# A change to a kernel

A Trainium2 kernel in raw Bass. Each change is traced through the code before it is run; then its result is given, and at the end why.

## The inputs

From the reference program:

~~~python
kernel_name = 'mk_early_fusion_d2_tok_img768_r4_2fb372'
~~~

The reference program's inputs, by name, type and shape:

~~~text
x: float32 [32, 96, 96, 3]
txt: float32 [32, 77, 192]
L0_tok_gamma: float32 [3840]
L0_tok_beta: float32 [3840]
L0_tok_W: float32 [3840, 192]
L0_tok_b: float32 [192]
L0_attn_w_qkv: float32 [576, 192]
L0_attn_w_proj: float32 [192, 192]
L0_attn_b_proj: float32 [192]
L0_ffn_v_w: float32 [192]
L0_ffn_v_b: float32 []
L0_ffn_gate_w: float32 [192, 8]
L0_ffn_gate_b: float32 [8]
L0_ffn_w1: float32 [8, 192, 768]
L0_ffn_b1: float32 [8, 768]
L0_ffn_w2: float32 [8, 768, 192]
L0_ffn_b2: float32 [8, 192]
L0_ffn_out_w: float32 [2, 192]
L0_ffn_out_b: float32 [192]
L0_ffn_bk_scale: float32 [192]
L1_attn_w_qkv: float32 [576, 192]
L1_attn_w_proj: float32 [192, 192]
L1_attn_b_proj: float32 [192]
L1_ffn_Wr: float32 [192, 8]
L1_ffn_W1: float32 [8, 192, 768]
L1_ffn_b1: float32 [8, 768]
L1_ffn_W2: float32 [8, 768, 192]
L1_ffn_b2: float32 [8, 192]
~~~

## The kernel

This version passes the check below. Parts that the changes do not touch are left out, as marked.

~~~python
from contextlib import ExitStack
import concourse.bass as bass
from concourse import mybir
F32 = mybir.dt.float32
F32R = mybir.dt.float32r
BF16 = mybir.dt.bfloat16
I32 = mybir.dt.int32
U32 = mybir.dt.uint32
ALU = mybir.AluOpType
ACT = mybir.ActivationFunctionType
AX = mybir.AxisListType
P = 128
S = 32
PATCH, CH, SHIFTS = 16, 3, 5
NPATCH = 36
NTXT = 77
T = NPATCH + NTXT
N = S * T
D = 192
HD = D // 2
HEADS, DH = 12, 16
G, R = 3, 4
E, F = 8, 768
FC = F // P
NF = PATCH * PATCH * SHIFTS * CH
NPIX = PATCH * PATCH * CH + 4 * PATCH * CH
KP = 120
NK = NPIX // KP
NTOK = S * NPATCH // P
TILES = 2 * N // P + E
ROW = 208
EPS_TOK, EPS = 1e-3, 1e-5
V_MAX, FEAT_MAX = 3.0, 10.0
UNUSED = 8192
C_EYE, C_TRI, C_ONE, C_IOTA, C_REV = 0, 128, 256, 384, 512
C_P1 = 640
C_IOT = C_P1 + 1
C_IOB = C_IOT + TILES
C_KEY = C_IOB + S
C_CEIL = C_KEY + E
NCEIL = N // P + 1
C_RST = C_CEIL + NCEIL
C_ALT = C_RST + E * S
C_NHALF = C_ALT + T
C_SEL = C_NHALF + S
C_END = C_SEL + S
FEAT_OPS = 13
CHAIN_PER_TILE = 2
CHAIN_TILES = (T - 1) // CHAIN_PER_TILE
class Idx:
    def __init__(self, m, c, U):
        self.m, self.c, self.U = m, c, U
    def __add__(self, o):
        return Idx(self.m, self.c + o, self.U)
    @property
    def val(self):
        return self.c if isinstance(self.m, int) and self.m == 0 else self.U * self.m + self.c
    @property
    def par(self):
        return self.c % self.U
    @property
    def turn(self):
        q = self.c // self.U
        return q if isinstance(self.m, int) and self.m == 0 else self.m + q
    def live(self, n):
        return not (isinstance(self.m, int) and self.m == 0) or 0 <= self.c < n
    def first(self, n):
        return isinstance(self.m, int) and self.m == 0 and self.c < n
def steps(eng, body, first, last, whole, U):
    lo = -(-whole[0] // U)
    hi = max(lo, (whole[1] + 1) // U)
    for k in range(first, lo * U):
        body(Idx(0, k, U))
    if hi > lo:
        with eng.Fori(lo, hi) as m:
            for u in range(U):
                body(Idx(m, u, U))
    for k in range(hi * U, last + 1):
        body(Idx(0, k, U))
def fusion_kernel(nc, ins, out):
    with ExitStack() as ctx:
        def sb(name, shape, dt=F32):
            return ctx.enter_context(nc.sbuf_tensor(name, shape, dt))
        def dram(name, shape, dt=F32):
            return nc.dram_tensor(name, shape, dt, kind="Internal").ap()
        sems = {}
        def sem(name):
            if name not in sems:
                sems[name] = ctx.enter_context(nc.semaphore(name))
            return sems[name]
# ... lines 91 to 94 left out
        ps = ctx.enter_context(nc.psum_tensor("ps", [P, 8, 512], F32))
# ... lines 96 to 113 left out
        def load(q, dst, src, s, n=16):
            q.dma_start(dst, src).then_inc(sem(s), n)
        UT = 3
        with ExitStack() as early:
            def tb(name, shape, dt=F32):
                return early.enter_context(nc.sbuf_tensor(name, shape, dt))
# ... lines 120 to 132 left out
        H = sb("H", [T, S * D])
        UA = 4
        bst = [sb(f"bst{i}", [T, 6]) for i in range(2)]
        bs2 = [sb(f"bs2{i}", [T, 6]) for i in range(2)]
        mv1 = [sb(f"mv1{i}", [T, 4]) for i in range(2)]
        mv2 = [sb(f"mv2{i}", [T, 4]) for i in range(2)]
        xn = [sb(f"xn{i}", [T, D]) for i in range(2)]
        xTh = [sb(f"xTh{i}", [P, 2, 2, T], F32R) for i in range(2)]
        xTl = [sb(f"xTl{i}", [P, 2, 2, T], F32R) for i in range(2)]
        hb = [sb(f"hb{i}", [T, D]) for i in range(2)]
        h2 = [sb(f"h2{i}", [T, D]) for i in range(UA)]
        x2 = [sb(f"x2{i}", [T, ROW]) for i in range(UA)]
        x2T = [sb(f"x2T{i}", [HD + 1, 2, T]) for i in range(2)]
        psc = sb("psc", [T, D])
# ... lines 147 to 156 left out
        with ExitStack() as mid:
            def ab(name, shape, dt=F32):
                return mid.enter_context(nc.sbuf_tensor(name, shape, dt))
# ... lines 160 to 169 left out
        with ExitStack() as mid:
# ... lines 171 to 184 left out
            CK = 8
# ... lines 186 to 196 left out
        with ExitStack() as mid:
            UM = 4
# ... lines 199 to 215 left out
        with ExitStack() as mid:
# ... lines 217 to 221 left out
            ypr = ab("ypr", [T, D])
        left = dict.fromkeys("a_h2 a_x2 a_ln a_hb a_bs a_mv a_cs a_nv a_x2T a_xT a_av a_xl a_qm "
                             "a_v a_vc a_pj a_g a_gc a_xc a_oc".split(), S)
        left |= dict.fromkeys("a_mvr a_nvr a_x2c a_qc a_s a_sub".split(), 2 * S)
        left |= dict.fromkeys([f"st_{x}{p}" for x in "hx" for p in range(UA)], 16 * (S // UA))
        left |= dict(a_yp=0, r_gap=1, r_cnt=1, r_exp=1, r_l=2 * S // CK, r_h=3 * (2 * S // CK), r_oh=2 * S // CK)
        left |= dict.fromkeys("m_gi m_si m_yw m_xT m_hT m_hc m_hd m_y m_dn".split(), TILES)
        left |= dict.fromkeys("m_act m_xc m_up".split(), 2 * TILES) | {"m_sc": 16 * TILES}
        left |= {f"m_g{p}": 16 * len(range(p, TILES, UM)) for p in range(UM)}
        def seen(eng, name, L, count):
            eng.wait_ge(sem(name), count + left[name] if L else count)
        def at(tile, i, n, width=None):
            return tile[:, bass.ds(i.val * n, width or n)]
        nhalf = cst[:, C_NHALF:C_NHALF + 1]
        block = ctx.enter_context(nc.Block())
        TOK = dict(first=-2, last=NTOK - 1, whole=(UT, NTOK - 1 - 2), U=UT)
# ... lines 238 to 246 left out
            def step(k):
                i = k + 5
                if i.c >= UT and i.live(NTOK):
                    e.wait_ge(sem("tk_cen"), i.val - 2)
                    load(e, pix[i.par][:, :], ins["pixels"][bass.ds(i.val * P, P), :], f"pix_in{i.par}")
                i = k
                if i.live(NTOK):
                    e.wait_ge(sem("tk_out"), i.val + 1)
                    load(e, tok_d[bass.ds(i.val * P, P), :], tout[i.par][:, :], f"tok_st{i.par}")
# ... lines 256 to 261 left out
            def step(k):
                i = k + 2
                if i.live(NTOK):
                    mu = tmu[i.par]
                    e.wait_ge(sem("tk_var"), i.val + 1)
                    e.tensor_tensor(mu[:, 2:3], mu[:, 1:2], epst[:, 0:1], ALU.add).then_inc(sem("tk_rs"), 1)
                    e.wait_ge(sem("tk_rs"), 2 * i.val + 1)
                    e.tensor_tensor(mu[:, 3:4], mu[:, 2:3], nhalf, ALU.pow).then_inc(sem("tk_rs"), 1)
            steps(e, step, **TOK)
        def tok_vector(e):
# ... lines 272 to 274 left out
            def weights():
                e.wait_ge(sem("gam_in"), 32)
                for s in range(SHIFTS):
                    e.wait_ge(sem(f"wsh_in{s}"), 16)
                    for k in range(NK):
                        if s == 0:
                            e.tensor_scalar(weff[:, k, :], wsh[:, s, k, :], gam[:, 0, s, k:k + 1], None,
                                            ALU.mult).then_inc(sem("weff"), 1)
                        else:
                            e.wait_ge(sem("weff"), (s - 1) * NK + k + 1)
                            e.scalar_tensor_tensor(out=weff[:, k, :], in0=wsh[:, s, k, :],
# ... lines 286 to 291 left out
            def centre(i):
                mu = tmu[i.par]
                e.wait_ge(sem(f"pix_in{i.par}"), 16 * (i.turn + 1))
                if not i.first(UT):
                    e.wait_ge(sem("tk_T"), i.val - 2)
                e.tensor_tensor_reduce(cen[i.par][:, :], pix[i.par][:, :], mult[:, :], 1.0 / NF, 0.0,
                                       ALU.mult, ALU.add, mu[:, 0:1]).then_inc(sem("tk_mu"), 1)
                e.wait_ge(sem("tk_mu"), i.val + 1)
                e.tensor_scalar(cen[i.par][:, :], pix[i.par][:, :], mu[:, 0:1], None,
                                ALU.subtract).then_inc(sem("tk_cen"), 1)
            def step(k):
                i = k + 2
# ... lines 304 to 321 left out
                if i.live(NTOK):
# ... lines 323 to 327 left out
                    if not i.first(UT):
                        e.wait_ge(sem(f"tok_st{i.par}"), 16 * i.turn)
                    e.scalar_tensor_tensor(out=tout[i.par][:, :], in0=ps[:, 6, 0:D], scalar=tmu[i.par][:, 3:4],
                                           in1=tbias[:, :], op0=ALU.mult, op1=ALU.add).then_inc(sem("tk_out"), 1)
# ... lines 332 to 348 left out
        def tok_tensor(e):
            e.wait_ge(sem("consts"), 16)
            def beta():
                e.wait_ge(sem("gam_in"), 32)
                for s in range(SHIFTS):
                    e.wait_ge(sem(f"wsh_in{s}"), 16)
                    for k in range(NK):
                        mm = e.matmul(ps[0:1, 7, 0:D], gam[:, 1, s, k:k + 1], wsh[:, s, k, :],
                                      start=(s == 0 and k == 0), stop=(s == SHIFTS - 1 and k == NK - 1))
                mm.then_inc(sem("beta_w"), 1)
                e.wait_ge(sem("brow"), 1)
                e.matmul(ps[:, 7, 0:D], cst[0:1, C_ONE:C_ONE + P], brow[:, :],
                         start=True, stop=True).then_inc(sem("beta_b"), 1)
            def step(k):
# ... lines 363 to 367 left out
                        e.wait_ge(sem("tk_zd"), i.val - 1)
                    for c in range(NK):
                        mm = e.transpose(ps[0:KP, 2 * i.par + c // 4, (c % 4) * P:(c % 4 + 1) * P],
                                         cen[i.par][:, c * KP:(c + 1) * KP], eye)
                    mm.then_inc(sem("tk_T"), 1)
                i = k
                if i.live(NTOK):
                    if i.first(1):
                        beta()
                        e.wait_ge(sem("weff"), SHIFTS * NK)
                    else:
                        e.wait_ge(sem("tk_out"), i.val)
                    e.wait_ge(sem("tk_za"), i.val + 1)
                    e.wait_ge(sem("tk_zd"), i.val + 1)
                    for c in range(NK):
                        mm = e.matmul(ps[:, 6, 0:D], zT[i.par][:, c, :], weff[:, c, :],
                                      start=(c == 0), stop=(c == NK - 1))
                    mm.then_inc(sem("tk_mm"), 1)
            steps(e, step, **TOK)
        ATT = dict(first=-6, last=S, whole=(4, S - 7), U=UA)
        HALVES = (slice(0, R // 2), slice(R // 2, R))
        def att_sync(e, L):
            if L == 0:
                e.wait_ge(sem("tk_out"), NTOK)
                for p in range(UT):
                    e.wait_ge(sem(f"tok_st{p}"), 16 * (NTOK // UT))
                e.wait_ge(sem("tk_mm"), NTOK)
                Hv = H[:, :].rearrange("t (s d) -> t s d", d=D)
                load(e, Hv[0:NPATCH], tok_d.rearrange("(s t) d -> t s d", t=NPATCH), "h_in0")
                load(e, Hv[NPATCH:T], ins["txt"].rearrange("s t d -> t s d"), "h_in0")
                load(e, wqr[:, :, :, :], ins["wqk0"], "w_in0")
                load(e, wvr[:, :, :], ins["wv0"], "w_in0")
                load(e, wpr[:, :, :], ins["wpr0"], "w_in0")
                load(e, bpr[:, :], ins["bpr0"], "w_in0")
                load(e, wg[:, :, :], ins["wg0"], "w_in0")
            else:
                e.wait_ge(sem("m_sc"), 16 * TILES)
                Hv = H[:, :].rearrange("t (s d) -> t s d", d=D)
                load(e, Hv, acc_d[0].rearrange("(s t) d -> t s d", t=T), "h_in1")
                load(e, wqr[:, :, :, :], ins["wqk1"], "w_in1")
                load(e, wvr[:, :, :], ins["wv1"], "w_in1")
                load(e, wraw[:, :, :], ins["wpr1"], "w_in1")
                load(e, bpr[:, :], ins["bpr1"], "w_in1")
                load(e, wg[:, :, :], ins["wg1"], "w_in1")
                load(e, spw[:, :], ins["spec_w"], "sp_in")
                load(e, bks[:, :], ins["spec_s"], "sp_in")
                e.wait_ge(sem("feats"), FEAT_OPS)
                load(e, feat_d.rearrange("c (s t) -> s c t", t=T), feat[:, 5:8, :], "feat_st")
                e.wait_ge(sem("feat_st"), 16)
                load(e, fT[:, :], feat_d, "feat_in")
            load(e, w1[:, :, :], ins[f"w1_{L}"], f"we_in{L}")
            load(e, w2[:, :, :], ins[f"w2_{L}"], f"we_in{L}")
            load(e, b2[:, :], ins[f"b2_{L}"], f"we_in{L}")
            def step(k):
                i = k
                if i.live(S):
                    seen(e, "a_h2", L, i.val + 1)
                    load(e, acc_d[L][bass.ds(i.val * T, T), :], h2[i.par][:, :], f"st_h{i.par}")
                i = k + -1
                if i.live(S):
                    seen(e, "a_x2", L, i.val + 1)
                    load(e, rows_d[L][bass.ds(i.val * T, T), :], x2[i.par][:, :], f"st_x{i.par}")
            steps(e, step, **ATT)
        def att_pool(e, L):
            if L == 0:
                e.wait_ge(sem("tk_out"), NTOK)
                e.wait_ge(sem("tk_mm"), NTOK)
                for q in range(UT):
                    e.wait_ge(sem(f"tok_st{q}"), 16 * (NTOK // UT))
                for p in range(UA):
                    e.memset(x2[p][:, D:ROW], 0.0).then_inc(sem("x2_set"), 1)
                for p in range(2):
                    e.memset(vv[p][:, :, :], 1.0).then_inc(sem("v_set"), 1)
                e.wait_ge(sem("x2_set"), UA)
                for p in range(UA):
                    e.memset(x2[p][:, D:D + 1], 1.0).then_inc(sem("x2_set"), 1)
            else:
                e.wait_ge(sem("sp_mm"), S // 2)
                for p in range(2):
                    e.memset(vb[p][:, :, :], 0.0).then_inc(sem("vb_set"), 1)
            e.wait_ge(sem(f"w_in{L}"), 80)
            def rstd(m, mv, i):
                seen(e, m, L, i.val + 1)
                e.tensor_tensor(mv[0:T, 2:3], mv[0:T, 1:2], epst[0:T, 1:2], ALU.add).then_inc(sem(m + "r"), 1)
                seen(e, m + "r", L, 2 * i.val + 1)
                e.tensor_tensor(mv[0:T, 3:4], mv[0:T, 2:3], nhalf[0:T], ALU.pow).then_inc(sem(m + "r"), 1)
            def step(k):
                i = k + 6
                if i.live(S):
                    rstd("a_mv", mv1[i.par % 2], i)
                i = k + 1
                if i.live(S):
                    seen(e, "a_ln", L, i.val + 1)
                    if not i.first(2):
                        seen(e, "a_h2", L, i.val - 1)
                    e.tensor_tensor(hb[i.par % 2][:, :], at(H, i, D), bpr[:, :], ALU.add).then_inc(sem("a_hb"), 1)
                i = k
                if i.live(S):
                    rstd("a_nv", mv2[i.par % 2], i)
            steps(e, step, **ATT)
        def part_view(b):
            return (ps[:, 4, 0:4 * T] if b == 4 else ps[:, 5, 0:2 * T]).rearrange("p (g i t) -> p g i t", i=2, t=T)
        def qk_tile(L, j):
            if L == 0:
                return (qT, kT)[j.c % 2][j.c // 2 % 2]
            return (qTb, kTb)[j.c % 2][j.c // 2 % 2]
        def att_vector(e, L):
            if L == 0:
                e.wait_ge(sem("x2_set"), 2 * UA)
                e.wait_ge(sem("v_set"), 2)
                for p in range(2):
                    e.memset(xTh[p][HD:P, :, :, :].bitcast(F32), 0.0).then_inc(sem("xz"), 1)
                    e.memset(xTl[p][HD:P, :, :, :].bitcast(F32), 0.0).then_inc(sem("xz"), 1)
                e.wait_ge(sem("wh"), 2)
                e.tensor_tensor(wql[:, :, :, :], wqr[:, :, :, :], wqh[:, :, :, :], ALU.subtract).then_inc(sem("wl"), 1)
                e.tensor_tensor(wvl[:, :, :], wvr[:, :, :], wvh[:, :, :], ALU.subtract).then_inc(sem("wl"), 1)
            else:
                prepare_vector(e)
            e.wait_ge(sem(f"h_in{L}"), 32 if L == 0 else 16)
            def residual(k):
                i = k
                if i.live(S):
                    seen(e, "a_pj", L, i.val + 1)
                    seen(e, "a_hb", L, i.val + 1)
                    if not i.first(UA):
                        seen(e, f"st_h{i.par}", L, 16 * i.turn)
                    y = ps[0:T, 6, 0:D]
                    if L == 1:
                        e.tensor_tensor(ypr[:, :], y, psc[:, :], ALU.mult).then_inc(sem("a_yp"), 1)
                        seen(e, "a_yp", L, i.val + 1)
                        y = ypr[:, :]
                    e.tensor_tensor(h2[i.par][:, :], y, hb[i.par % 2][:, :], ALU.add).then_inc(sem("a_h2"), 1)
                    seen(e, "a_h2", L, i.val + 1)
                    e.bn_stats(bs2[i.par % 2][:, :], h2[i.par][:, :]).then_inc(sem("a_cs"), 1)
                    seen(e, "a_cs", L, i.val + 1)
            def step(k):
                i = k + 5
                if i.live(S):
                    mv = mv1[i.par % 2]
                    seen(e, "a_mvr", L, 2 * i.val + 2)
                    if not i.first(2):
                        seen(e, "a_xT", L, i.val - 1)
                    e.tensor_scalar(xn[i.par % 2][:, :], at(H, i, D), mv[:, 0:1], mv[:, 3:4],
                                    ALU.subtract, ALU.mult).then_inc(sem("a_ln"), 1)
                i = k + 6
                if i.live(S):
                    e.bn_stats(bst[i.par % 2][:, :], at(H, i, D)).then_inc(sem("a_bs"), 1)
                i = k + 1
                if i.live(S) and L == 0:
                    for h, rr in enumerate(HALVES):
                        sc = ps[0:T, rr, 0:G * T].rearrange("n r (g m) -> n r g m", g=G)
                        mx3 = mx[:, :].rearrange("n (r g) -> n r g", r=R)[:, rr, :]
                        seen(e, "a_s", L, 2 * i.val + h + 1)
                        e.tensor_reduce(mx3, sc, AX.X, ALU.max).then_inc(sem("a_mx"), 1)
                        seen(e, "a_mx", L, 2 * i.val + h + 1)
                        e.tensor_tensor(pr[:, rr, :, :], sc, mx3.unsqueeze(3).broadcast_to([T, 2, G, T]),
                                        ALU.subtract).then_inc(sem("a_sub"), 1)
                if i.live(S) and L == 1:
                    for h, rr in enumerate(HALVES):
                        seen(e, "a_s", L, 2 * i.val + h + 1)
                        e.tensor_scalar(binq[i.par % 2][:, rr, :, :], ps[0:T, rr, 0:G * T].rearrange("n r (g m) -> n r g m", g=G),
                                        0.0, None, ALU.is_gt).then_inc(sem("a_sub"), 1)
                i = k + -1
                if i.live(S):
                    mv = mv2[i.par % 2]
                    seen(e, "a_nvr", L, 2 * i.val + 2)
                    if not i.first(UA):
                        seen(e, f"st_x{i.par}", L, 16 * i.turn)
                        seen(e, "a_x2T", L, i.val - 3)
                    e.tensor_scalar(x2[i.par][:, 0:D], h2[i.par][:, :], mv[:, 0:1], mv[:, 3:4],
                                    ALU.subtract, ALU.mult).then_inc(sem("a_x2"), 1)
                if (k + 6).live(S):
                    seen(e, "a_bs", L, k.val + 7)
                i = k + 2
                if i.live(S):
                    seen(e, "a_v", L, i.val + 1)
                    if not i.first(2):
                        seen(e, "a_av", L, i.val - 1)
                    src = ps[0:T, 7, 0:D].rearrange("n (h d) -> n h d", h=HEADS)
                    if L == 0:
                        e.tensor_copy(vv[i.par % 2][:, :, 0:DH], src).then_inc(sem("a_vc"), 1)
                    else:
                        e.tensor_scalar(vb[i.par % 2][:, :, 0:DH], src, 0.0, 0.5,
                                        ALU.is_ge, ALU.subtract).then_inc(sem("a_vc"), 1)
                i = k + 6
                if i.live(S):
                    e.bn_aggr(mv1[i.par % 2][:, 0:2], bst[i.par % 2][:, :]).then_inc(sem("a_mv"), 1)
                if L == 1:
                    residual(k)
                j = k + 3
                if j.live(S) and L == 1:
                    seen(e, "a_qm", L, j.val + 1)
                    if not j.first(UA):
                        seen(e, "a_s", L, 2 * (j.val - 2))
                    for b, gs in ((4, slice(0, 2)), (5, slice(2, 3))):
                        e.tensor_scalar(qk_tile(L, j)[:, gs, :, :], part_view(b), 0.0, 0.5,
                                        ALU.is_ge, ALU.subtract).then_inc(sem("a_qc"), 1)
                if L == 1 and k.live(S):
                    e.bn_aggr(mv2[k.par % 2][:, 0:2], bs2[k.par % 2][:, :]).then_inc(sem("a_nv"), 1)
                i = k
                if i.live(S) and L == 0:
                    av = ps[0:T, 6, 0:G * P].rearrange("n (h d) -> n h d", h=HEADS)
                    seen(e, "a_aT", L, i.val + 1)
                    e.reciprocal(rs[:, :], av[:, :, DH]).then_inc(sem("a_rc"), 1)
                    seen(e, "a_rc", L, i.val + 1)
                    if not i.first(1):
                        seen(e, "a_oT", L, i.val)
                    e.tensor_tensor(on[:, :, :], av[:, :, 0:DH], rs[:, :].unsqueeze(2).broadcast_to([T, HEADS, DH]),
                                    ALU.mult).then_inc(sem("a_on"), 1)
                i = k + 1
                if i.live(S) and L == 0:
                    seen(e, "a_pt", L, 2 * i.val + 2)
                    e.tensor_copy(pT[:, 2:4, :, :], ps[0:T, 2:4, 0:G * T].rearrange("m r (g n) -> m r g n", g=G)
                                  ).then_inc(sem("a_pd"), 1)
                i = k + 5
                if i.live(S):
                    seen(e, "a_xc", L, i.val + 1)
                    pb = i.c // 2 % 2
                    e.tensor_tensor(xTl[pb][0:HD, :, i.c % 2, :], ps[0:HD, 4, 0:2 * T].rearrange("p (c t) -> p c t", c=2),
                                    xTh[pb][0:HD, :, i.c % 2, :], ALU.subtract).then_inc(sem("a_xl"), 1)
                if L == 0:
                    residual(k)
                i = k + -1
                if i.live(S):
                    seen(e, "a_g", L, i.val + 1)
                    e.tensor_copy(at(lgt, i, E + 1), ps[0:T, 7, 0:E + 1]).then_inc(sem("a_gc"), 1)
                if L == 0 and k.live(S):
                    e.bn_aggr(mv2[k.par % 2][:, 0:2], bs2[k.par % 2][:, :]).then_inc(sem("a_nv"), 1)
            steps(e, step, **ATT)
        def att_scalar(e, L):
            if L == 0:
                e.wait_ge(sem("w_in0"), 80)
                e.copy(wqh[:, :, :, :], wqr[:, :, :, :]).then_inc(sem("wh"), 1)
                e.copy(wvh[:, :, :], wvr[:, :, :]).then_inc(sem("wh"), 1)
            else:
                prepare_scalar(e)
            def step(k):
                def exp(h):
                    i = k + 1
                    if i.live(S) and L == 0:
                        seen(e, "a_sub", L, 2 * i.val + h + 1)
                        e.activation(pr[:, HALVES[h], :, :], pr[:, HALVES[h], :, :], ACT.Exp).then_inc(sem("a_e"), 1)
                exp(0)
                i = k
                if i.live(S):
                    seen(e, "a_av", L, i.val + 1)
                    if L == 0:
                        if not i.first(1):
                            seen(e, "a_aT", L, i.val)
                        e.copy(avT[:, :], ps[:, 6, 0:G * T]).then_inc(sem("a_ac"), 1)
                    else:
                        if not i.first(1):
                            seen(e, "a_pj", L, i.val)
                        e.copy(oTb[:, :, :], ps[:, 6, 0:G * T].rearrange("p (g t) -> p g t", g=G)
                               ).then_inc(sem("a_oc"), 1)
                exp(1)
                i = k + 1
                if i.live(S) and L == 0:
                    seen(e, "a_pt", L, 2 * i.val + 1)
                    e.copy(pT[:, 0:2, :, :], ps[0:T, 0:2, 0:G * T].rearrange("m r (g n) -> m r g n", g=G)
                           ).then_inc(sem("a_pa"), 1)
                j = k + 3
                if j.live(S) and L == 0:
                    seen(e, "a_qm", L, j.val + 1)
                    if not j.first(UA):
                        seen(e, "a_s", L, 2 * (j.val - 2))
                    scale = 1.0 if j.c % 2 else DH ** -0.5
                    for b, gs in ((4, slice(0, 2)), (5, slice(2, 3))):
                        e.mul(qk_tile(L, j)[:, gs, :, :], part_view(b), scale).then_inc(sem("a_qc"), 1)
                i = k + -1
                if i.live(S):
                    seen(e, "a_x2T", L, i.val + 1)
                    if not i.first(2):
                        seen(e, "a_g", L, i.val - 1)
# ... lines 642 to 645 left out
                if i.live(S):
                    seen(e, "a_xT", L, i.val + 1)
                    if not i.first(UA):
                        seen(e, "a_v", L, i.val - 2)
                    e.copy(xTh[i.c // 2 % 2][0:HD, :, i.c % 2, :], ps[0:HD, 4, 0:2 * T].rearrange("p (c t) -> p c t", c=2)
# ... lines 651 to 658 left out
        def att_tensor(e, L):
            if L == 0:
                e.wait_ge(sem("wl"), 2)
                e.wait_ge(sem("xz"), 4)
            else:
                prepare_tensor(e)
                e.wait_ge(sem("signs"), 5)
            e.wait_ge(sem(f"w_in{L}"), 80)
            dh = 32 if L == 0 else DH
            passes = ((0, 0), (0, 1), (1, 0)) if L == 0 else ((0, 0), (0, 1))
            wq_, wv_, x_ = (wqh, wql), (wvh, wvl), (xTh, xTl)
            def turn(k, h):
                i = k + 1
                if i.live(S) and L == 0:
                    seen(e, "a_e", L, 2 * i.val + h + 1)
                    for r in range(HALVES[h].start, HALVES[h].stop):
                        for g in range(G):
                            mm = e.transpose(ps[0:T, r, g * T:(g + 1) * T], pr[:, r, g, :], eye[0:T, 0:T])
                    mm.then_inc(sem("a_pt"), 1)
            def project(k):
                i = k
                if i.live(S):
                    seen(e, "a_oc", L, i.val + 1)
                    if L == 0:
                        for c in range(2):
                            mm = e.matmul(ps[0:T, 6, 0:D], oT[:, c, :], wpr[:, c, :], start=(c == 0), stop=(c == 1))
                    else:
                        for g in range(G):
                            mm = e.matmul(ps[0:T, 6, 0:D], oTb[:, g, :], wprb[:, g, :],
                                          start=(g == 0), stop=(g == G - 1))
                    mm.then_inc(sem("a_pj"), 1)
            def step(k):
                i = k + 1
                if i.live(S):
                    seen(e, "a_qc", L, 2 * (i.val + 2 - i.c % 2))
                    pb, u = i.c // 2 % 2, i.c % 2
                    q_, k_ = (qT[pb], kT[pb]) if L == 0 else (kTb[pb], qTb[pb])
                    for h, rr in enumerate(HALVES):
                        if not i.first(1):
                            if L == 0:
                                seen(e, ("a_pa", "a_pd")[h], L, i.val)
                            else:
                                seen(e, "a_sub", L, 2 * i.val + h - 1)
                        for g in range(G):
                            for r in range(rr.start, rr.stop):
                                mm = e.matmul(ps[0:T, r, g * T:(g + 1) * T], q_[32 * r:32 * r + dh, g, u, :],
                                              k_[32 * r:32 * r + dh, g, u, :], start=True, stop=True)
                        mm.then_inc(sem("a_s"), 1)
                i = k
                if i.live(S):
                    seen(e, "a_vc", L, i.val + 1)
                    if not i.first(1):
                        seen(e, "a_h2" if L == 0 else "a_yp", L, i.val)
                    if L == 0:
                        seen(e, "a_pa", L, i.val + 1)
                        seen(e, "a_pd", L, i.val + 1)
                    else:
                        seen(e, "a_sub", L, 2 * i.val + 2)
                    for g in range(G):
                        for r in range(R):
                            v_ = vv[i.par % 2] if L == 0 else vb[i.par % 2]
                            w_ = pT[:, r, g, :] if L == 0 else binq[i.par % 2][:, r, g, :]
                            mm = e.matmul(ps[32 * r:32 * r + 32, 6, g * T:(g + 1) * T], v_[:, R * g + r, :], w_,
                                          start=True, stop=True)
                    mm.then_inc(sem("a_av"), 1)
                i = k + 2
                if i.live(S):
                    seen(e, "a_xl", L, i.val + 1)
                    if (k + -2).live(S):
                        seen(e, "a_gc", L, k.val - 1)
                    elif not i.first(1):
                        seen(e, "a_vc", L, i.val)
                    n_ = 2 * len(passes)
                    for c in range(2):
                        for a, b in passes:
                            n_ -= 1
                            mm = e.matmul(ps[0:T, 7, 0:D], x_[b][i.c // 2 % 2][:, c, i.c % 2, :], wv_[a][:, c, :],
                                          start=(n_ == 2 * len(passes) - 1), stop=(n_ == 0))
                    mm.then_inc(sem("a_v"), 1)
                turn(k, 0)
                if L == 1:
                    project(k)
                i = k
                if i.live(S) and L == 0:
                    seen(e, "a_ac", L, i.val + 1)
                    for g in range(G):
                        mm = e.transpose(ps[0:T, 6, g * P:(g + 1) * P], avT[:, g * T:(g + 1) * T], eye)
                    mm.then_inc(sem("a_aT"), 1)
                j = k + 3
                if j.live(S):
                    p = j.c // 2 * 2 - j.c
                    seen(e, "a_xl", L, j.val + p + 2)
                    if (k + 4).live(S):
                        seen(e, "a_xl", L, k.val + 5)
                    for g in range(G):
                        n_ = 0
                        for c in range(2):
                            for a, b in passes:
                                mm = e.matmul(ps[:, 4 + g // 2, g % 2 * 2 * T:(g % 2 + 1) * 2 * T],
                                              wq_[a][:, c, G * (j.c % 2) + g, :],
                                              x_[b][j.c // 2 % 2][:, c, :, :].rearrange("p i t -> p (i t)"),
                                              start=(n_ == 0), stop=(n_ == 2 * len(passes) - 1))
                                n_ += 1
                    mm.then_inc(sem("a_qm"), 1)
                turn(k, 1)
                i = k + -1
                if i.live(S):
                    seen(e, "a_x2", L, i.val + 1)
                    if (k + 2).live(S):
                        seen(e, "a_vc", L, k.val + 3)
                    e.transpose(ps[0:HD, 7, 0:T], x2[i.par][:, 0:HD], eye[0:T, 0:T])
                    e.transpose(ps[0:HD + 1, 7, T:2 * T], x2[i.par][:, HD:D + 1],
                                eye[0:T, 0:T]).then_inc(sem("a_x2T"), 1)
                i = k + 5
                if i.live(S):
                    seen(e, "a_ln", L, i.val + 1)
                    if (k + 3).live(S):
                        seen(e, "a_qc", L, 2 * (k.val + 4))
                    elif not i.first(1):
                        seen(e, "a_xl", L, i.val)
                    e.transpose(ps[0:HD, 4, 0:T], xn[i.par % 2][:, 0:HD], eye[0:T, 0:T])
                    e.transpose(ps[0:HD, 4, T:2 * T], xn[i.par % 2][:, HD:D], eye[0:T, 0:T]).then_inc(sem("a_xT"), 1)
                i = k
                if i.live(S) and L == 0:
                    seen(e, "a_on", L, i.val + 1)
                    o = on[:, :, :].rearrange("n h d -> n (h d)")
                    e.transpose(ps[0:HD, 6, 0:T], o[:, 0:HD], eye[0:T, 0:T])
                    e.transpose(ps[0:HD, 6, T:2 * T], o[:, HD:D], eye[0:T, 0:T]).then_inc(sem("a_oT"), 1)
                i = k + -1
                if i.live(S):
                    seen(e, "a_x2c", L, 2 * i.val + 2)
                    for c in range(2):
                        kk = HD + c
                        mm = e.matmul(ps[0:T, 7, 0:E + 1], x2T[i.par % 2][0:kk, c, :], wg[0:kk, c, :],
                                      start=(c == 0), stop=(c == 1))
                    mm.then_inc(sem("a_g"), 1)
                if L == 0:
                    project(k)
            steps(e, step, **ATT)
        def prepare_scalar(e):
            e.wait_ge(sem("w_in1"), 80)
            e.activation(waq[:, :, :], wqr[0:HD, :, :, :].rearrange("p c j o -> p c (j o)"), ACT.Abs).then_inc(sem("wabs"), 1)
            e.activation(wav[:, :, :], wvr[0:HD, :, :], ACT.Abs).then_inc(sem("wabs"), 1)
            e.activation(wap[:, :, :], wraw[:, :, :], ACT.Abs).then_inc(sem("wabs"), 1)
        def prepare_tensor(e):
            half_w = G * P
            e.wait_ge(sem("wabs"), 3)
            for b in range(2):
                for c in range(2):
                    e.matmul(ps[:, b, 0:half_w], cst[0:HD, C_ONE:C_ONE + P],
                             waq[:, c, b * half_w:(b + 1) * half_w], start=(c == 0), stop=(c == 1))
            for c in range(2):
                e.matmul(ps[:, 2, 0:D], cst[0:HD, C_ONE:C_ONE + P], wav[:, c, :], start=(c == 0), stop=(c == 1))
            for g in range(G):
                mm = e.matmul(ps[0:T, 3, 0:D], cst[:, C_ONE:C_ONE + T], wap[:, g, :], start=(g == 0), stop=(g == G - 1))
            mm.then_inc(sem("abs_sum"), 1)
            e.wait_ge(sem("chain"), 4 * (T - 1) + 3)
            e.matmul(ps[0:S, 6, 0:2 * T], cst[0:2 * S, C_SEL:C_SEL + S], xy[:, :], start=True,
                     stop=True).then_inc(sem("chain_b"), 1)
            e.wait_ge(sem("feat_in"), 16)
            e.wait_ge(sem("spg"), 1)
            for i in range(S):
                if i % 2 == 0 and i >= 4:
                    e.wait_ge(sem("sp_add"), i // 2 - 1)
                mm = e.matmul(ps[0:T, 4 + i // 2 % 2, (i % 2) * D:(i % 2 + 1) * D], fT[:, i * T:(i + 1) * T],
                              spg[:, :], start=True, stop=True)
                if i % 2:
                    mm.then_inc(sem("sp_mm"), 1)
        def prepare_vector(e):
            seq = [0]
            def chained(ins_):
                seq[0] += 1
                ins_.then_inc(sem("feats"), 1)
                e.wait_ge(sem("feats"), seq[0])
            fw = xy[0:S, :].rearrange("s (t c) -> s t c", c=2)
            av = avec[0:S, :].rearrange("s (t c) -> s t c", c=2)
            bw = ps[0:S, 6, 0:2 * T].rearrange("s (t c) -> s t c", c=2)
            alt = cst[0:S, C_ALT:C_ALT + T]
            e.wait_ge(sem("chain_b"), 1)
            f = [feat[:, j, :] for j in range(8)]
            chained(e.tensor_tensor(f[0], fw[:, :, 0], bw[:, ::-1, 0], ALU.add))
            chained(e.tensor_tensor(f[0], f[0], av[:, :, 0], ALU.subtract))
            chained(e.tensor_tensor(f[0], f[0], alt, ALU.mult))
            chained(e.tensor_tensor(f[1], fw[:, :, 1], bw[:, ::-1, 1], ALU.add))
            chained(e.tensor_tensor(f[1], f[1], av[:, :, 1], ALU.subtract))
            chained(e.tensor_tensor(f[2], f[0], f[0], ALU.mult))
            chained(e.tensor_tensor(f[3], f[1], f[1], ALU.mult))
            chained(e.tensor_tensor(f[2], f[2], f[3], ALU.add))
            chained(e.reciprocal(f[4], f[2]))
            chained(e.tensor_tensor(f[5], f[0], f[4], ALU.mult))
            chained(e.scalar_tensor_tensor(out=f[6], in0=f[1], scalar=-1.0, in1=f[4], op0=ALU.mult, op1=ALU.mult))
            chained(e.tensor_scalar(feat[:, 5:7, :], feat[:, 5:7, :], FEAT_MAX, -FEAT_MAX, ALU.min, ALU.max))
            e.memset(f[7], 1.0).then_inc(sem("feats"), 1)
            e.wait_ge(sem("abs_sum"), 1)
            e.tensor_scalar(wqr[:, :, :, :], wqr[:, :, :, :], 0.0, 0.5, ALU.is_ge, ALU.subtract).then_inc(sem("signs0"), 1)
            e.tensor_scalar(wvr[:, :, :], wvr[:, :, :], 0.0, 0.5, ALU.is_ge, ALU.subtract).then_inc(sem("signs0"), 1)
            e.wait_ge(sem("signs0"), 2)
            for c in range(2):
                two = lambda w: w[:, c, :, :].rearrange("p (b j) o -> p b (j o)", b=2)
                e.scalar_tensor_tensor(out=two(wqh), in0=ps[:, 0:2, 0:G * P], scalar=0.0, in1=two(wqr),
                                       op0=ALU.is_gt, op1=ALU.mult).then_inc(sem("signs"), 1)
                e.scalar_tensor_tensor(out=wvh[:, c, :], in0=ps[:, 2, 0:D], scalar=0.0, in1=wvr[:, c, :],
                                       op0=ALU.is_gt, op1=ALU.mult).then_inc(sem("signs"), 1)
            e.tensor_scalar(wprb[:, :, :], wraw[:, :, :], 0.0, 0.5, ALU.is_ge, ALU.subtract).then_inc(sem("signs"), 1)
            e.tensor_scalar(psc[:, :], ps[0:T, 3, 0:D], 4.0 / D, None, ALU.mult).then_inc(sem("psc"), 1)
            e.wait_ge(sem("sp_in"), 32)
# ... lines 865 to 873 left out
        KB = 2 * S
        def route_vector(e, L):
            seq = [0]
            def chained(ins_):
                seq[0] += 1
                ins_.then_inc(sem(f"r_dve{L}"), 1)
                e.wait_ge(sem(f"r_dve{L}"), seq[0])
            def bc(x, axis, shape):
                return x.unsqueeze(axis).broadcast_to(shape)
            TSE, TES = [T, S, E], [T, E, S]
            seen(e, "a_gc", L, S)
            lg = lgt[:, :].rearrange("t (s e) -> t s e", e=E + 1)
            keys = bc(cst[0:T, C_KEY:C_KEY + E], 1, TSE)
# ... lines 887 to 898 left out
            chained(e.tensor_tensor(msk[:, :, :].rearrange("t e s -> t s e"), sel[0][:, :, :], sel[1][:, :, :], ALU.add))
            e.tensor_tensor(wts[:, 0, :], top[1][:, :], top[0][:, :], ALU.subtract).then_inc(sem("r_gap"), 1)
            seen(e, "r_cnt", L, 1)
            within = ps[0:T, 0, 0:E * S]
# ... lines 903 to 908 left out
            chained(e.tensor_tensor_scan(cnt[:, 1, :], cst[0:T, C_ONE:C_ONE + E], cnt[:, 0, :], 0.0, ALU.mult, ALU.add))
            chained(e.tensor_tensor(cnt[:, 2, :], cnt[:, 1, :], cnt[:, 0, :], ALU.subtract))
            chained(e.tensor_scalar(cnt[:, 3, :], cnt[:, 2, :], float(P), None, ALU.mult))
            pos2 = pos[:, :, :].rearrange("t e s -> t (e s)")
            chained(e.tensor_tensor(pos2, inc2, total, ALU.subtract))
            chained(e.tensor_tensor(pos2, pos2, within, ALU.add))
            chained(e.tensor_tensor(pos[:, :, :], pos[:, :, :], bc(cnt[:, 3, :], 2, TES), ALU.add))
# ... lines 916 to 953 left out
            chained(e.scalar_tensor_tensor(out=tid[:, :], in0=tks[:, 1, :], scalar=float(T), in1=tks[:, 0, :],
                                           op0=ALU.mult, op1=ALU.add))
            chained(e.tensor_tensor(gidx[:, :], tid[:, :], used[:, :], ALU.subtract))
            chained(e.tensor_scalar(used[:, :], used[:, :], -UNUSED - 1.0, float(UNUSED), ALU.mult, ALU.add))
            chained(e.tensor_tensor(sidx[:, :], tid[:, :], used[:, :], ALU.add))
# ... lines 959 to 978 left out
        def route_scalar(e, L):
            seen(e, "r_gap", L, 1)
            e.activation(wts[:, 1, :], wts[:, 0, :], ACT.Exp).then_inc(sem("r_exp"), 1)
        def route_sync(e, L):
            for p in range(UA):
                seen(e, f"st_x{p}", L, 16 * (S // UA))
            e.wait_ge(sem(f"r_dve{L}"), ROUTE_COMB[L])
            load(e, rows_d[L].rearrange("(s t) c -> t s c", t=T)[:, :, D + 1:D + 1 + E], comb[:, :, :], f"comb{L}")
        EXP = dict(first=-2, last=TILES - 1, whole=(4, TILES - 1 - 4), U=UM)
        def exp_pool(e, L):
            e.wait_ge(sem(f"comb{L}"), 16)
            for p in range(UA):
                seen(e, f"st_h{p}", L, 16 * (S // UA))
            e.wait_ge(sem(f"r_dve{L}"), ROUTE_ALL[L])
            bound = e.to_reg(N - 1)
            def copy_index(cur_, table, count, i):
                e.tensor_copy(cur_[i.par][:, :], at(table, i, 1)).then_inc(sem(count), 1)
            def gather(i):
                e.indirect_dma_start(out=xg[i.par][:, :], out_offset=None, in_=rows_d[L],
                                     in_offset=bass.IndirectOffsetOnAxis(ap=gcur[i.par][:, :], axis=0),
                                     bounds_check=bound, oob_is_err=False).then_inc(sem(f"m_g{i.par}"), 16)
# ... lines 1000 to 1007 left out
            def step(k):
# ... lines 1009 to 1019 left out
                if i.live(TILES):
                    seen(e, "m_gi", L, i.val + 1)
                    seen(e, "m_xT", L, k.val + 1)
                    if (i + 1).live(TILES):
                        seen(e, f"m_g{(k + 1).par}", L, 16 * ((k + 1).turn + 1))
                        copy_index(gcur, gidx, "m_gi", i + 1)
                    gather(i)
            steps(e, step, first=0, last=TILES - 1, whole=(4, TILES - 1 - 5), U=UM)
            seen(e, "m_sc", L, 16 * TILES)
        def expert_of(e, i):
            return e.value_load(eti[0:1, bass.ds(i.val, 1)], min_val=0, max_val=E - 1)
        def exp_tensor(e, L):
            e.wait_ge(sem(f"r_dve{L}"), ROUTE_ALL[L])
            e.wait_ge(sem(f"we_in{L}"), 48)
            def step(k):
# ... lines 1035 to 1041 left out
                if i.live(TILES):
                    seen(e, f"m_g{i.par}", L, 16 * (i.turn + 1))
                    if not i.first(1):
                        seen(e, "m_xc", L, 2 * i.val)
# ... lines 1046 to 1070 left out
        def exp_scalar(e, L):
            func = ACT.Gelu_apprx_tanh if L == 0 else ACT.Relu
            def step(k):
                i = k
# ... lines 1075 to 1096 left out
        def exp_vector(e, L):
# ... lines 1098 to 1139 left out
            if L == 0:
                assert CHAIN_TILES % UM == 0 and CHAIN_PER_TILE * CHAIN_TILES == T - 1
                steps(e, lambda k: step(k, True), first=0, last=CHAIN_TILES - 1, whole=(UM, CHAIN_TILES - 1), U=UM)
                for k in range(CHAIN_TILES, TILES):
                    step(Idx(0, k, UM), False)
            else:
                steps(e, lambda k: step(k, False), first=0, last=TILES - 1, whole=(4, TILES - 1), U=UM)
        ROUTE_COMB, ROUTE_ALL = {}, {}
        @block.vector
        def _(e):
            tok_vector(e)
            for L in range(2):
                att_vector(e, L)
                ROUTE_ALL[L] = route_vector(e, L)
                ROUTE_COMB[L] = ROUTE_ALL[L] - 6
                exp_vector(e, L)
        @block.scalar
        def _(e):
            tok_scalar(e)
            for L in range(2):
                att_scalar(e, L)
                route_scalar(e, L)
                exp_scalar(e, L)
        @block.tensor
        def _(e):
            tok_tensor(e)
            for L in range(2):
                att_tensor(e, L)
                route_tensor(e, L)
                exp_tensor(e, L)
        @block.gpsimd
        def _(e):
            tok_pool(e)
            for L in range(2):
                att_pool(e, L)
                exp_pool(e, L)
        @block.sync
        def _(e):
            tok_sync(e)
            for L in range(2):
                att_sync(e, L)
                route_sync(e, L)
def _constants():
# ... lines 1183 to 1195 left out
    c[:, C_RST:C_RST + E * S] = np.tile(np.arange(S) > 0, E)
# ... lines 1197 to 1200 left out
def _rim(a, fill=0):
    import numpy as np
    q = PATCH
    lead = a.shape[:-3]
    parts = (a[..., 1:q + 1, 1:q + 1, :], a[..., 0, 1:q + 1, :], a[..., q + 1, 1:q + 1, :],
             a[..., 1:q + 1, 0, :], a[..., 1:q + 1, q + 1, :])
    return np.concatenate([x.reshape(*lead, -1) for x in parts], axis=-1)
def _layout(a):
# ... lines 1209 to 1218 left out
    def spread(v):
        v = v.reshape(q, q, SHIFTS, CH, -1)
        r = np.zeros((SHIFTS, v.shape[-1], q + 2, q + 2, CH), v.dtype)
        for s, (di, dj) in enumerate(off):
            r[s, :, 1 + di:1 + di + q, 1 + dj:1 + dj + q] = v[:, :, s].transpose(3, 0, 1, 2)
        return _rim(r).transpose(0, 2, 1)
# ... lines 1225 to 1230 left out
    out["mult"] = np.tile((m > 0).sum(0).astype(np.float32)[None], (P, 1))
# ... lines 1232 to 1234 left out
    for L in range(2):
# ... lines 1236 to 1243 left out
        if L == 0:
            out["wpr0"] = halves(wp)
        else:
            pad = z(G, R, 32, D)
            pad[:, :, :DH] = wp.reshape(G, R, DH, D)
            out["wpr1"] = np.ascontiguousarray(pad.reshape(G, P, D).transpose(1, 0, 2))
        out[f"bpr{L}"] = np.tile(a[f"L{L}_attn_b_proj"][None], (T, 1))
        g = z(D + 2, E + 1)
        if L == 0:
# ... lines 1253 to 1255 left out
            g[D, E] = a["L0_ffn_v_b"]
        else:
            g[:D, :E] = a["L1_ffn_Wr"]
        wg = z(HD + 1, 2, E + 1)
        wg[:HD, 0], wg[:, 1] = g[:HD], g[HD:D + 1]
        out[f"wg{L}"] = wg
        u1, c1, u2, c2 = [a[f"L0_ffn_{k}" if L == 0 else f"L1_ffn_{k}"] for k in
                          (("w1", "b1", "w2", "b2") if L == 0 else ("W1", "b1", "W2", "b2"))]
        wu = z(HD + 1, 2, E, F)
        wu[:HD] = u1.reshape(E, 2, HD, F).transpose(2, 1, 0, 3)
# ... lines 1266 to 1268 left out
        out[f"b2_{L}"] = np.tile(c2.reshape(1, E * D), (P, 1))
    out["spec_w"] = np.concatenate([a["L0_ffn_out_w"], a["L0_ffn_out_b"][None]], 0)
    out["spec_s"] = np.tile(a["L0_ffn_bk_scale"][None], (3, 1))
    return {k: np.ascontiguousarray(v) for k, v in out.items()}
def kernel(**inputs):
# ... lines 1274 to 1279 left out
    for name, v in laid.items():
        arrays[f"in_{name}"] = v
        aps[name] = nc.dram_tensor(f"in_{name}", v.shape, mybir.dt.from_np(v.dtype), kind="ExternalInput").ap()
    out = nc.dram_tensor("out", (S, T, D), F32, kind="ExternalOutput").ap()
# ... lines 1284 to 1287 left out
~~~

## The check

Each version is built for the chip and then run in the instruction-level simulator with its race detector on. The run must end, and the outputs must be finite and agree with the reference within bounds. A version can fail by a data race, a semaphore race, a deadlock, NaN or inf, wrong values, a read of memory that it has not written, or a refusal by the build. The simulator fills memory that was never written with NaN and refuses most reads of bytes that still belong to an earlier tile.

## Change 1, to the kernel above

~~~diff
--- before.py
+++ after.py
@@ -463,7 +463,14 @@
                     e.tensor_tensor(hb[i.par % 2][:, :], at(H, i, D), bpr[:, :], ALU.add).then_inc(sem("a_hb"), 1)
                 i = k
                 if i.live(S):
-                    rstd("a_nv", mv2[i.par % 2], i)
+                    mv = mv2[i.par % 2]
+                    rstd("a_nv", mv, i)
+                    seen(e, "a_nvr", L, 2 * i.val + 2)
+                    if not i.first(UA):
+                        seen(e, f"st_x{i.par}", L, 16 * i.turn)
+                        seen(e, "a_x2T", L, i.val - 3)
+                    e.tensor_scalar(x2[i.par][:, 0:D], h2[i.par][:, :], mv[:, 0:1], mv[:, 3:4],
+                                    ALU.subtract, ALU.mult).then_inc(sem("a_x2"), 1)
             steps(e, step, **ATT)
         def part_view(b):
             return (ps[:, 4, 0:4 * T] if b == 4 else ps[:, 5, 0:2 * T]).rearrange("p (g i t) -> p g i t", i=2, t=T)
@@ -527,15 +534,6 @@
                         seen(e, "a_s", L, 2 * i.val + h + 1)
                         e.tensor_scalar(binq[i.par % 2][:, rr, :, :], ps[0:T, rr, 0:G * T].rearrange("n r (g m) -> n r g m", g=G),
                                         0.0, None, ALU.is_gt).then_inc(sem("a_sub"), 1)
-                i = k + -1
-                if i.live(S):
-                    mv = mv2[i.par % 2]
-                    seen(e, "a_nvr", L, 2 * i.val + 2)
-                    if not i.first(UA):
-                        seen(e, f"st_x{i.par}", L, 16 * i.turn)
-                        seen(e, "a_x2T", L, i.val - 3)
-                    e.tensor_scalar(x2[i.par][:, 0:D], h2[i.par][:, :], mv[:, 0:1], mv[:, 3:4],
-                                    ALU.subtract, ALU.mult).then_inc(sem("a_x2"), 1)
                 if (k + 6).live(S):
                     seen(e, "a_bs", L, k.val + 7)
                 i = k + 2
~~~

### Trace

1. The diff, hunk by hunk.
   - Hunk 1 (`att_pool`): after `rstd("a_nv", ...)` at index k, Pool waits on `a_nvr`, `st_x`, `a_x2T`. It then writes `x2[i.par][:, 0:D]` from `h2` and `mv2` and increments `a_x2`.
   - Hunk 2 (`att_vector`): the same write at index k-1 goes, with its waits on `a_nvr`, `st_x`, `a_x2T`. No buffer or shape changes. PSUM bank 7 is reached indirectly, since TensorE waits on `a_x2` before transposing into it.

2. Is the operation legal on Pool? `x2`, `h2` and `mv2` are fp32 SBUF tensors with [T,1] scalars. No PSUM operand appears, so the Trainium skill's "PSUM — Partial Sum Buffer" ban on GpSimd PSUM access is not touched.

3. Are the inputs ready? `h2` is ordered by `a_h2` before `bn_stats`, then `a_cs`, then `bn_aggr`, then `a_nv`. Columns 2 and 3 of `mv2` are awaited through `a_nvr >= 2*i+2`; for i=0 that is 2, met by the `pow`. In L=1 `left` adds 64 to `a_nvr` and 32 to `a_x2`. Pool is now the only incrementer of both, so the counts hold.

4. Can VectorE overwrite `mv2`, `bs2` or `h2` too early, now that its `a_nvr` wait is gone? At step i+1 VectorE waits on `a_g >= i+1`. That follows x2T(i), which follows Pool's x2(i), which follows `a_nv`(i). `bn_stats`(i+2), `bn_aggr`(i+2) and h2(i+4) all come later. Closed in both layers.

5. Can x2 slots be overwritten early? i=4 waits on `st_x0 >= 16` and `a_x2T >= 1`. A middle trip, k=10, has turn 2 and waits on `st_x2 >= 32` and `a_x2T >= 7`. The last, k=31, has turn 7 and waits on 112 and 28. Between layers, `comb0` follows all `st_x`, and `r_dve0` follows `a_gc`. These close it.

6. Is there a cycle? Pool step k needs `bn_aggr`(k) from VectorE step k, and x2T(k-4) from TensorE step k-3. VectorE step k needs hb(k) from Pool step k-1 and a_g(k-1), which needs x2(k-1), also Pool step k-1. Every edge goes to earlier work, so no deadlock appears.

7. Did the old place of `a_x2` on VectorE order something else? Bank 7 is shared by the V product, the x2 transposes and the gate logits. gc(j) reads `ps[0:T, 7, 0:E + 1]` at VectorE step j+1. The next transposes, x2T(j+1), run at TensorE step j+2. Their guard is `a_x2` plus `if (k + 2).live(S): seen(e, "a_vc", ...)`. While k+2 is live, the V product at that step first waits on `a_gc >= k-1`, covering gc(k-2). At k=29 this is `a_gc >= 28`, so gc(27) is covered.

8. TensorE step k=30: index 32 is not live, so both the `a_gc` wait and the `a_vc` wait vanish. x2T(29) has only `a_x2 >= 30` (plus 32 in L=1). Before the change, x2(29) was issued by VectorE at step 30, after gc(28) at step 29. The "ScalarE/VectorE/GpSimdE queues are strict FIFO" statement puts gc(28) ahead.

9. After the change x2(29) needs only `bn_aggr`(29). In L=0 this is the last operation of VectorE step 29, after gc(28), so that layer stays ordered. In L=1 the step issues `residual(k)`, the `a_qc` conversions, `bn_aggr` with `a_nv`, then xTl, then `e.tensor_copy(at(lgt, i, E + 1), ps[0:T, 7, 0:E + 1])`. gc(28) comes after the increment that releases Pool.

10. Does another wait on TensorE at L=1, k=30 cover gc(28)? Without the layer offsets: `a_qc` 64 is from VectorE step 28; `a_sub` at most 62 is from step 29, before `bn_aggr`; `a_vc` 31 is from step 28; `a_yp` 30 is from the residual of step 29, also before gc(28). `a_oc` 31 comes from ScalarE after `a_av` and `a_pj`, whose printed waits hold no `a_gc`. Parts of `att_scalar` are left out, but `a_oc`'s lines are printed. Nothing printed covers gc(28).

11. The rows overlap: the transposes write `ps[0:HD, 7, 0:T]`, that is partitions 0–95, columns 0–112; gc reads partitions 0–112, columns 0–8. Both the bytes and the bank × quadrant coincide. Step 31 repeats it: x2T(30) against gc(29), where `a_sub` 64 and `a_yp` 31 precede gc(29). Step 32 repeats it for x2T(31) against gc(30).

12. Weighing: inputs, slots, counts and progress all close. The missing order is a TensorE write against a VectorE read of PSUM bank 7, in layer 1's last three trips. Pool's delay may usually hide it in time, but no semaphore orders it, so a race detector should report it before any wrong logit appears. The forecast is a data race.

Verdict before the run: it fails with a data race (chance of passing: 8 in 100).

### Result

The version failed with a data race.

~~~text
PsumBankConflict: PSUM bank conflict (core 0): PE WRITE(ps) and the earlier DVE READ(ps) both use PSUM bank 7, partitions 0-31, and nothing orders them: the earlier instruction is DVE instruction #1933 and engine PE is only synchronized with DVE instructions through #1932.
Prior Instruction I-2612 : DVE TensorCopy wait:S[a_g]>=61 out=[dt.float32@lgt_set+252:[[288, 113], [1, 9]]] in=[dt.float32@ps_set+3584:[[4096, 113], [1, 9]]]  update:S[a_gc]++1
Current Instruction I-8508 :  PE Matmult wait:S[a_x2]>=62 out=[dt.float32@ps_set+3584:[[4096, 96], [1, 113]]] in=[dt.float32@cst_set:[[1207, 113], [1, 113]], dt.float32@x21_set:[[208, 113], [1, 96]]] start_tensor_calc=True stop_tensor_calc=True is_transpose=True tile_size=(128, 128) tile_position=(0, 0) 
~~~

## Trying a fix

Steps 8 to 11 found this. With layer 1's offset of 32, `a_g` 61 marks gc(28), the DVE read, and `a_x2` 62 marks x2T(29), the PE write, in bank 7. Trips 30 to 32 need `a_gc` at least `i`.

~~~diff
--- before.py
+++ after.py
@@ -765,4 +765,6 @@
                     if (k + 2).live(S):
                         seen(e, "a_vc", L, k.val + 3)
+                    else:
+                        seen(e, "a_gc", L, i.val)
                     e.transpose(ps[0:HD, 7, 0:T], x2[i.par][:, 0:HD], eye[0:T, 0:T])
                     e.transpose(ps[0:HD + 1, 7, T:2 * T], x2[i.par][:, HD:D + 1],
~~~

The new wait asks for `a_gc` 29, 30 and 31 at steps 30 to 32, plus 32 in layer 1, covering each earlier gate read. Those reads need only gate logits that TensorE produced one step before, so no cycle appears. Later `a_gc` increments follow the new transposes. Earlier trips keep the V product's wait. Counts and space do not change; the remaining risk is an ordering that the moved write removed among left-out lines. Chance of passing: 91 in 100.

The patched version passed the check.

The run confirms the missing order; on a chip the patched version was not run. The `else` cures the fault and keeps the change whole. It gives up overlap in layer 1's last three transposes, and adds redundant order in layer 0, where `a_nv` already follows the gate copy. The forecast's "need only gate logits" holds for the copy's own wait; its place in the queue also puts it behind `residual(k)`. No other printed place needs the wait.

## Why change 1 failed

On VectorE's in-order queue, an instruction's increment on completion also vouches for the Vector instructions issued before it. When `x2` was written on VectorE, `a_x2` also vouched for the previous gate copy. On Pool it vouches for VectorE work only up to the `a_nv` increment, which in layer 1 comes before that copy.

The Trainium skill's "PSUM — Partial Sum Buffer" page makes such an overlap `PSUM_COLLISION`, with colliding reads mostly wrong. The logits could be wrong on a chip if the two overlap; intervening matmuls may hide it.

The trace in hindsight. The trace's forecast was right and reached the real cause. Steps 8 to 11 decided it, and the message names exactly the predicted kind of access pair.

Step 9 is false in one detail. It says that in L=1 "the step issues `residual(k)`, the `a_qc` conversions, `bn_aggr` with `a_nv`, then xTl". At k=29 the conversions and xTl have indices 32 and 34, which are not live, so `bn_aggr` directly precedes the copy.

The queue order that step 8 relies on was accepted by the checker in the passing kernel.

The further pairs in step 11 recount correctly. The same `else` covers them, but no run tested them alone.

To carry over. When a producer moves to another engine, list what its semaphore implied about earlier work on the old queue. Check this especially in the last trips, where guards such as `(k + 2).live(S)` drop the other waits.
